# A change to a kernel

A Trainium2 kernel in raw Bass. Each change is traced through the code before it is run; then its result is given, and at the end why.

## The inputs

The reference program's inputs, by name, type and shape:

~~~text
x: float32 [4, 256, 256]
fside_BxSxS_0: float32 [4, 256, 256]
cond_512: float32 [4, 64]
L0_cond_w: float32 [256]
L0_cond_u: float32 [256]
L0_ffn_A: float32 [8, 64, 256]
L0_ffn_Bw: float32 [8, 256, 64]
L0_ffn_Wg: float32 [8, 256]
L1_cond_w: float32 [256]
L1_cond_u: float32 [256]
L1_ffn_w1: float32 [1024, 256]
L1_ffn_b1: float32 [1024]
L1_ffn_w2: float32 [256, 1024]
L1_ffn_b2: float32 [256]
~~~

## The kernel

This version passes the check below. Parts that the changes do not touch are left out, as marked.

~~~python
from contextlib import ExitStack
import concourse.bass as bass
from concourse import mybir
ALU = mybir.AluOpType
ACT = mybir.ActivationFunctionType
F32 = mybir.dt.float32
F32R = mybir.dt.float32r
BF16 = mybir.dt.bfloat16
U32 = mybir.dt.uint32
AX_X = mybir.AxisListType.X
P = 128
EXP30 = 1.0686474581524463e13
def adaln_ffn_kernel(nc, x, fside, cond, w_l0, u_l0, A, Bw, Wg, w_l1, u_l1, w1, b1, w2, b2, out):
    NB, T, C = x.shape
    NE, R, _ = A.shape
    DFF = w1.shape[0]
    TD = cond.shape[1]
    NC = C // P
    NT = T // P
    NI = NB * NT
    ER = NE * R
    NM = ER // P
    NF = DFF // P
    NJ = NF // 2
    NV = 4 * NC
    LAYERS = 2
    EXTRA_SCALE = 4.0
    assert NC == 2 and NT == 2 and ER == 512 and NF == 8 and NB == 4
    with ExitStack() as ctx:
        def sb(name, shape, dt=F32, where=ctx):
            return where.enter_context(nc.sbuf_tensor(name, shape, dt))
        def sem(name):
            return ctx.enter_context(nc.semaphore(name))
        bank = [ctx.enter_context(nc.psum_tensor(f"bank{k}", [P, 512], F32)) for k in range(8)]
        ident = sb("ident", [P, P])
        identb = sb("identb", [P, P], BF16)
# ... lines 37 to 42 left out
        decay = sb("decay", [P, LAYERS, NC, NB])
        one_less_d2 = sb("one_less_d2", [P, LAYERS, NC, NB])
        b2_all = sb("b2_all", [P, C])
        x_nat = sb("x_nat", [P, NI, C])
        FT = sb("FT", [P, NB, NC, T])
        vs = sb("vs", [P, NB, NC, T])
        kv = sb("kv", [P, NB, NC, 2, T])
        euk = sb("euk", [P, NB, NC, T])
        scan1 = sb("scan1", [P, NB, NC, 2, T])
        nd = [sb(f"nd{l}", [P, NB, NC, 2, T]) for l in range(LAYERS)]
# ... lines 53 to 56 left out
        AT = sb("AT", [P, NC, ER])
        BT = sb("BT", [P, NM, C])
        w1T = sb("w1T", [P, NC, DFF], F32R)
        w2T = sb("w2T", [P, NF, C], F32R)
# ... lines 61 to 70 left out
        grec = sb("grec", [P, NI])
        mask = sb("mask", [P, 2 * NT, P], BF16)
        mask_rows = sb("mask_rows", [P, 2, T], BF16)
        hm = sb("hm", [P, 2, NM, T])
        h32 = sb("h32", [P, NF, T])
        outb = sb("outb", [P, 2, C])
# ... lines 77 to 92 left out
        x1b = sb("x1b", [P, NI, C])
        def per(kind, n):
            return [sem(f"{kind}_{k}") for k in range(n)]
        F_loaded, x_loaded = per("F_loaded", NB), per("x_loaded", NB)
        b1_loaded, b1T_ready = sem("b1_loaded"), sem("b1T_ready")
        vec_loaded, cond_loaded, b2_loaded = sem("vec_loaded"), sem("cond_loaded"), sem("b2_loaded")
        Wg_loaded, A_loaded, B_loaded = sem("Wg_loaded"), sem("A_loaded"), sem("B_loaded")
        w_loaded = per("w_loaded", 2)
        consts_ready, identb_ready = sem("consts_ready"), sem("identb_ready")
        FT_psum, xT_psum = sem("FT_psum"), sem("xT_psum")
        vec_psum, vecs_ready = sem("vec_psum"), sem("vecs_ready")
        small_dve, small_act, decay_ready = sem("small_dve"), sem("small_act"), sem("decay_ready")
        ek_exp, ekv_ready = sem("ek_exp"), sem("ekv_ready")
        ek_ready, vs_ready, qsig_ready = sem("ek_ready"), sem("vs_ready"), sem("qsig_ready")
        FT_ready, sig_ready = sem("FT_ready"), sem("sig_ready")
        euk_ready = per("euk_ready", LAYERS)
        fwd_done, scaled, bwd_done = per("fwd_done", LAYERS), per("scaled", LAYERS), per("bwd_done", LAYERS)
        clip_ready = per("clip_ready", LAYERS)
        den_ready, eukv_ready, num_ready = per("den_ready", LAYERS), per("eukv_ready", LAYERS), per("num_ready", LAYERS)
        ln_done, rec_ready = per("ln_done", LAYERS), per("rec_ready", LAYERS)
        dr_ready, q_ready, ratio_ready = per("dr_ready", LAYERS), per("q_ready", LAYERS), per("ratio_ready", LAYERS)
        Wg_psum, A_psum, B_psum = sem("Wg_psum"), sem("A_psum"), sem("B_psum")
        WgT_ready, AT_ready, BT_ready = sem("WgT_ready"), sem("AT_ready"), sem("BT_ready")
        wsum_ready, wtot_psum, thr_ready = sem("wsum_ready"), sem("wtot_psum"), sem("thr_ready")
# ... lines 117 to 120 left out
        max_ready, negmax_ready, idx_ready = sem("max_ready"), sem("negmax_ready"), sem("idx_ready")
        mask_ready, gsum_ready, grec_ready = sem("mask_ready"), sem("gsum_ready"), sem("grec_ready")
        hm_ready, mask_psum, mask_copied = sem("hm_ready"), sem("mask_psum"), sem("mask_copied")
        y_psum, x1_ready, x1b_ready = sem("y_psum"), sem("x1_ready"), sem("x1b_ready")
        x1T_psum, tanh_ready, xin_ready = sem("x1T_psum"), sem("tanh_ready"), sem("xin_ready")
        xhi_ready, xlo_ready = sem("xhi_ready"), sem("xlo_ready")
        g_psum, h32_ready, hhi_ready, hlo_ready = sem("g_psum"), sem("h32_ready"), sem("hhi_ready"), per("hlo_ready", NJ)
        o_psum, out_ready = sem("o_psum"), sem("out_ready")
        out_stored = per("out_stored", 2)
        F_bank = [0, 1, 7, 0]
        x_bank = [2, 3, 4, 5]
        A_bank, B_bank = [1, 2], [3, 4]
        WT_BANK = 7
        x1T_bank = [6, 7]
        MASK_BANK, H_BANK, Y_BANK, MISC_BANK = 0, 2, 4, 6
        VEC_AT, WG_AT, B1_AT, LOGIT_AT = 0, 32, 64, 128
        def chunked(k):
            return bank[k][:, :].rearrange("p (c t) -> p c t", c=NC)
        def in_turn(eng, done, b):
            if b:
                eng.wait_ge(done, b)
        def scale_wait(eng, l, b, c):
            eng.wait_ge(decay_ready, 4)
            eng.wait_ge(fwd_done[l], 2 * NC * b + 2 * (c + 1))
            in_turn(eng, scaled[l], NC * b + c)
        def scale_by(eng, l, b, c):
            scale_wait(eng, l, b, c)
            part = scan1[:, b, c, :, 0:T - 1]
            eng.tensor_scalar(part, part, one_less_d2[:, l, c, b:b + 1], 1.0, ALU.mult, ALU.mult).then_inc(scaled[l], 1)
        def scale_values(eng, b):
            eng.wait_ge(FT_ready, b + 1)
            eng.wait_ge(small_dve, 4)
            in_turn(eng, vs_ready, b)
            eng.tensor_scalar(vs[:, b], FT[:, b], out_scale[:, b:b + 1], 1.0, ALU.mult, ALU.mult).then_inc(vs_ready, 1)
        def times_values(eng, b):
            eng.wait_ge(vs_ready, b + 1)
            eng.wait_ge(ek_ready, b + 1)
            in_turn(eng, ekv_ready, b)
            eng.tensor_tensor(kv[:, b, :, 0, :], kv[:, b, :, 1, :], vs[:, b], ALU.mult).then_inc(ekv_ready, 1)
        def add_b2(eng, i):
            eng.wait_ge(b2_loaded, 16)
            eng.wait_ge(x1_ready, i + 1)
            in_turn(eng, x1b_ready, i)
            eng.tensor_tensor(x1b[:, i], x_nat[:, i], b2_all[:, :], ALU.add).then_inc(x1b_ready, 1)
        def clip_euk(eng, l, b):
            eng.wait_ge(euk_ready[l], NC * b + NC)
            in_turn(eng, clip_ready[l], b)
            eng.tensor_scalar(euk[:, b], euk[:, b], EXP30, None, ALU.min).then_inc(clip_ready[l], 1)
        def add_den(eng, l, b):
            eng.wait_ge(clip_ready[l], b + 1)
            eng.wait_ge(bwd_done[l], 2 * NC * (b + 1))
            in_turn(eng, den_ready[l], b)
            den = nd[l][:, b, :, 1, :]
            eng.tensor_tensor(den, euk[:, b], den, ALU.add).then_inc(den_ready[l], 1)
        def times_v(eng, l, b):
            eng.wait_ge(den_ready[l], b + 1)
            in_turn(eng, eukv_ready[l], b)
            if eng is nc.vector and b == 0:
                eng.scalar_tensor_tensor(euk[:, b], euk[:, b], out_scale[:, b:b + 1], FT[:, b], ALU.mult, ALU.mult).then_inc(eukv_ready[l], 1)
            else:
                eng.wait_ge(vs_ready, b + 1)
                eng.tensor_tensor(euk[:, b], euk[:, b], vs[:, b], ALU.mult).then_inc(eukv_ready[l], 1)
        def add_num(eng, l, b):
            num = nd[l][:, b, :, 0, :]
            eng.wait_ge(bwd_done[l], 2 * NC * (b + 1))
            eng.wait_ge(eukv_ready[l], b + 1)
            in_turn(eng, num_ready[l], b)
            eng.tensor_tensor(num, num, euk[:, b], ALU.add).then_inc(num_ready[l], 1)
        def den_times_rec(eng, l, b):
            eng.wait_ge(rec_ready[l], b + 1)
            in_turn(eng, dr_ready[l], b)
            eng.tensor_tensor(scan1[:, b, :, 1, :], nd[l][:, b, :, 1, :], scan1[:, b, :, 0, :], ALU.mult).then_inc(dr_ready[l], 1)
        def num_times_rec(eng, l, b):
            num = nd[l][:, b, :, 0, :]
            eng.wait_ge(rec_ready[l], b + 1)
            eng.wait_ge(num_ready[l], b + 1)
            in_turn(eng, q_ready[l], b)
            eng.tensor_tensor(num, num, scan1[:, b, :, 0, :], ALU.mult).then_inc(q_ready[l], 1)
        def times_sigmoid(eng, b):
            num = nd[0][:, b, :, 0, :]
            eng.wait_ge(q_ready[0], b + 1)
            eng.wait_ge(sig_ready, b + 1)
            in_turn(eng, qsig_ready, b)
            eng.tensor_tensor(num, num, sig[:, b], ALU.mult).then_inc(qsig_ready, 1)
        def xin_low(eng, b):
            eng.wait_ge(xhi_ready, b + 1)
            if b >= 2:
                eng.wait_ge(g_psum, NJ * (b - 1))
            in_turn(eng, xlo_ready, b)
            eng.tensor_tensor(xin_lo[:, b % 2], sig[:, b], xin_hi[:, b % 2].bitcast(F32), ALU.subtract).then_inc(xlo_ready, 1)
        def h_low(eng, b, j):
            eng.wait_ge(hhi_ready, NJ * b + j + 1)
            if b >= 2:
                eng.wait_ge(o_psum, NT * (b - 1))
            eng.tensor_tensor(h_lo[:, b % 2, 2 * j:2 * j + 2], h32[:, 2 * j:2 * j + 2], h_hi[:, b % 2, 2 * j:2 * j + 2].bitcast(F32),
                              ALU.subtract).then_inc(hlo_ready[j], 1)
        block = ctx.enter_context(nc.Block())
        @block.sync
        def _(sp):
            F_tiles = fside.rearrange("b (n p) c -> b p n c", p=P)
            x_tiles = x.rearrange("b (n p) c -> b p n c", p=P)
            sp.dma_start(F_nat[:, 0], F_tiles[0]).then_inc(F_loaded[0], 16)
            sp.dma_start(cond_all[:, :, :].rearrange("p b d -> p (b d)"),
                         cond.rearrange("b d -> (b d)").rearrange("(a n) -> a n", a=1).broadcast_to([P, NB * TD])).then_inc(cond_loaded, 16)
            for b in range(NB):
                sp.dma_start(x_nat[:, NT * b:NT * (b + 1)], x_tiles[b]).then_inc(x_loaded[b], 16)
            sp.dma_start(F_nat[:, 1], F_tiles[1]).then_inc(F_loaded[1], 16)
            sp.dma_start(Wg_nat[:, :], Wg).then_inc(Wg_loaded, 16)
            sp.dma_start(b1_rows[:, :], b1.rearrange("(c p) -> c p", p=P)).then_inc(b1_loaded, 16)
            sp.dma_start(A_nat[:, :, :], A.rearrange("e r c -> (e r) c").rearrange("(m p) c -> p m c", p=P)).then_inc(A_loaded, 16)
            for c in range(NC):
                sp.dma_start(B_nat[:, c], Bw[:, c * P:(c + 1) * P, :].rearrange("e o r -> o e r")).then_inc(B_loaded, 16)
            for b in range(2, NB):
                sp.dma_start(F_nat[:, b], F_tiles[b]).then_inc(F_loaded[b], 16)
            sp.dma_start(w1_nat[:, :, :], w1.rearrange("(n p) c -> p n c", p=P)).then_inc(w_loaded[0], 16)
            sp.dma_start(w2_nat[:, :, :], w2.rearrange("(n p) f -> p n f", p=P)).then_inc(w_loaded[1], 16)
            sp.dma_start(b2_all[:, :], b2.rearrange("(a n) -> a n", a=1).broadcast_to([P, C])).then_inc(b2_loaded, 16)
            out_tiles = out.rearrange("b (n p) c -> (b n) p c", p=P)
            for i in range(NI):
                sp.wait_ge(out_ready, i + 1)
                sp.dma_start(out_tiles[i], outb[:, i % 2]).then_inc(out_stored[i % 2], 16)
            for k in range(2):
                sp.wait_ge(out_stored[k], 16 * NI // 2)
        @block.gpsimd
        def _(pool):
# ... lines 246 to 306 left out
        def _(act):
            act.preload_act_table_set("natural_log_exp_and_others")
            def load_rows(k, v):
                act.dma_start(vec_rows[NC * k:NC * (k + 1), :], v.rearrange("(c p) -> c p", p=P)).then_inc(vec_loaded, 16)
# ... lines 311 to 314 left out
            def cond_exp():
                act.wait_ge(small_dve, 1)
                act.activation(tf[:, 1], tf[:, 0], ACT.Exp, scale=-1.0).then_inc(small_act, 1)
            def decay_exps():
                act.wait_ge(vecs_ready, 1)
                wcols = vecs[:, 0:4 * NC].rearrange("p (l k c) -> p l k c", l=LAYERS, k=2)[:, :, 0, :]
                act.activation(edecay[:, :, :], wcols, ACT.Exp).then_inc(small_act, 1)
                act.wait_ge(small_act, 2)
                act.activation(edecay[:, :, :], edecay[:, :, :], ACT.Exp, scale=-1.0).then_inc(small_act, 1)
            def exps_F(b):
                act.wait_ge(FT_psum, b + 1)
                act.activation(kv[:, b, :, 1, :], chunked(F_bank[b]), ACT.Exp).then_inc(ek_exp, 1)
                act.activation(FT[:, b], chunked(F_bank[b]), ACT.Copy).then_inc(FT_ready, 1)
            def exps_uF(l, b):
                act.wait_ge(vecs_ready, 1)
                act.wait_ge(FT_ready, b + 1)
                if l:
                    act.wait_ge(num_ready[l - 1], b + 1)
                for c in range(NC):
                    at = NC * (2 * l + 1) + c
                    act.activation(euk[:, b, c], FT[:, b, c], ACT.Exp, bias=vecs[:, at:at + 1]).then_inc(euk_ready[l], 1)
            def scale(l, b, c):
                scale_wait(act, l, b, c)
                part = scan1[:, b, c, :, 0:T - 1]
                act.activation(part, part, ACT.Copy, scale=one_less_d2[:, l, c, b:b + 1]).then_inc(scaled[l], 1)
            def reciprocal(l, b):
                act.wait_ge(den_ready[l], b + 1)
                rec = scan1[:, b, :, 0, :]
                act.activation(rec, nd[l][:, b, :, 1, :], ACT.Ln).then_inc(ln_done[l], 1)
                act.wait_ge(ln_done[l], b + 1)
                act.activation(rec, rec, ACT.Exp, scale=-1.0).then_inc(rec_ready[l], 1)
            def sigmoids():
                act.preload_act_table_set("sigmoid_and_others")
                for b in range(NB):
                    act.wait_ge(xT_psum, b + 1)
                    act.activation(sig[:, b], chunked(x_bank[b]), ACT.Sigmoid).then_inc(sig_ready, 1)
                act.preload_act_table_set("natural_log_exp_and_others")
            def gate_exp(b):
                act.wait_ge(negmax_ready, b + 1)
                for i in range(NT * b, NT * (b + 1)):
                    act.activation(gexp[:, i], logits[:, i], ACT.Exp, bias=negmax[:, i:i + 1], accum_out=gsum[:, i:i + 1]).then_inc(gsum_ready, 1)
            def copy_mask(b):
                act.wait_ge(mask_psum, b + 1)
                if b >= 2:
                    act.wait_ge(hm_ready, 2 * (b - 1))
                act.activation(mask_rows[:, b % 2], bank[MASK_BANK + b % 2][:, 0:P].bitcast(BF16), ACT.Copy).then_inc(mask_copied, 1)
            def evacuate_Wg():
                act.wait_ge(Wg_psum, 1)
                act.activation(b1T[:, :], bank[MISC_BANK][:, B1_AT:B1_AT + NF], ACT.Copy).then_inc(b1T_ready, 1)
                act.activation(WgT[:, :, :].rearrange("p c e -> p (c e)"), bank[MISC_BANK][:, WG_AT:WG_AT + NC * NE], ACT.Copy).then_inc(WgT_ready, 1)
            def evacuate_A(c):
                act.wait_ge(A_psum, c + 1)
                act.activation(AT[:, c], bank[A_bank[c]][:, :], ACT.Copy).then_inc(AT_ready, 1)
            def evacuate_B(k):
                act.wait_ge(B_psum, k + 1)
                act.activation(BT[:, 2 * k:2 * k + 2].rearrange("p m o -> p (m o)"), bank[B_bank[k]][:, :], ACT.Copy,
                               scale=EXTRA_SCALE).then_inc(BT_ready, 1)
            def abs_sum(k):
                act.wait_ge(w_loaded[k], 16)
                if k:
                    act.wait_ge(wsum_ready, k)
                flat = (w1_nat if k == 0 else w2_nat)[:, :, :].rearrange("p a b -> p (a b)")
                act.activation(h32[:, :, :].rearrange("p f t -> p (f t)"), flat, ACT.Abs, accum_out=wsum[:, k:k + 1]).then_inc(wsum_ready, 1)
            def evacuate_wT(k):
                act.wait_ge(qT_psum, k + 1)
                if k < 4:
                    dst = w1T[:, k // 2, 4 * P * (k % 2):4 * P * (k % 2 + 1)]
                else:
                    dst = w2T[:, 2 * (k - 4):2 * (k - 4) + 2].rearrange("p f d -> p (f d)")
                act.activation(dst, bank[WT_BANK][:, :], ACT.Copy, scale=0.5 if k < 4 else 1.0).then_inc(wT_ready, 1)
            def tanh(b):
                act.wait_ge(x1T_psum, b + 1)
                act.wait_ge(ratio_ready[0], b + 1)
                act.activation(sig[:, b], chunked(x1T_bank[b % 2]), ACT.Tanh, scale=0.5).then_inc(tanh_ready, 1)
            def xin_high(b):
                act.wait_ge(xin_ready, b + 1)
                if b >= 2:
                    act.wait_ge(g_psum, NJ * (b - 1))
                act.activation(xin_hi[:, b % 2], sig[:, b], ACT.Copy).then_inc(xhi_ready, 1)
            def gelus(b, j):
                act.wait_ge(b1T_ready, 1)
                act.wait_ge(g_psum, NJ * b + j + 1)
                if b:
                    act.wait_ge(hlo_ready[j], b)
                for f in (2 * j, 2 * j + 1):
                    act.activation(h32[:, f], bank[j][:, (f % 2) * T:(f % 2 + 1) * T], ACT.Gelu,
                                   bias=b1T[:, f:f + 1]).then_inc(h32_ready, 1)
            def h_high(b, j):
                act.wait_ge(h32_ready, NF * b + 2 * j + 2)
                if b == 0:
                    act.wait_ge(qT_psum, 8)
                elif b >= 2:
                    act.wait_ge(o_psum, NT * (b - 1))
                act.activation(h_hi[:, b % 2, 2 * j:2 * j + 2], h32[:, 2 * j:2 * j + 2], ACT.Copy).then_inc(hhi_ready, 1)
            exps_F(0)
            cond_exp()
# ... lines 411 to 507 left out
        def _(dve):
            dve.wait_ge(cond_loaded, 16)
            dve.tensor_reduce(tf[:, 0], cond_all[:, :, :], AX_X, ALU.add).then_inc(small_dve, 1)
            dve.wait_ge(consts_ready, 2)
            dve.tensor_copy(identb[:, :], ident[:, :]).then_inc(identb_ready, 1)
            dve.tensor_scalar(minus_identb[:, :], ident[:, :], -1.0, None, ALU.mult).then_inc(identb_ready, 1)
            def vectors():
                dve.wait_ge(vec_psum, 1)
                dve.tensor_copy(vecs[:, :], bank[MISC_BANK][:, VEC_AT:VEC_AT + NV]).then_inc(vecs_ready, 1)
            def scales():
                dve.wait_ge(small_act, 1)
                dve.tensor_scalar(tf[:, 1], tf[:, 1], 1.0, None, ALU.add).then_inc(small_dve, 1)
                dve.wait_ge(small_dve, 2)
                dve.reciprocal(tf[:, 2], tf[:, 1]).then_inc(small_dve, 1)
                dve.wait_ge(small_dve, 3)
                dve.tensor_scalar(out_scale[:, :], tf[:, 2], -0.2, -0.8, ALU.mult, ALU.add).then_inc(small_dve, 1)
                dve.tensor_scalar(tf[:, 0], tf[:, 2], 0.5, 0.5, ALU.mult, ALU.add).then_inc(small_dve, 1)
            def decays():
                dve.wait_ge(small_dve, 5)
                dve.wait_ge(small_act, 3)
                for l in range(LAYERS):
                    for c in range(NC):
                        dve.tensor_scalar(decay[:, l, c], tf[:, 0], edecay[:, l, c:c + 1], None, ALU.mult).then_inc(small_dve, 1)
                dve.wait_ge(small_dve, 9)
                flat = "p l c b -> p (l c b)"
                dve.scalar_tensor_tensor(one_less_d2[:, :, :, :].rearrange(flat), decay[:, :, :, :].rearrange(flat), -1.0,
                                         decay[:, :, :, :].rearrange(flat), ALU.mult, ALU.mult).then_inc(decay_ready, 3)
                dve.wait_ge(decay_ready, 3)
                dve.tensor_scalar(one_less_d2[:, :, :, :].rearrange(flat), one_less_d2[:, :, :, :].rearrange(flat), 1.0, None,
                                  ALU.add).then_inc(decay_ready, 1)
            def keys_values(b):
                dve.wait_ge(ek_exp, b + 1)
                dve.wait_ge(FT_ready, b + 1)
                dve.tensor_scalar(kv[:, b, :, 1, :], kv[:, b, :, 1, :], EXP30, None, ALU.min).then_inc(ek_ready, 1)
                if b == 0:
                    dve.wait_ge(ek_ready, 1)
                    dve.scalar_tensor_tensor(kv[:, b, :, 0, :], kv[:, b, :, 1, :], out_scale[:, b:b + 1], FT[:, b], ALU.mult,
                                             ALU.mult).then_inc(ekv_ready, 1)
            def forward(l, b, c):
                dve.wait_ge(ekv_ready, b + 1)
                dve.wait_ge(ek_ready, b + 1)
                if l:
                    dve.wait_ge(ratio_ready[0], b + 1)
                for q in range(2):
                    dve.tensor_tensor_scan(scan1[:, b, c, q], decay[:, l, c, b:b + 1].broadcast_to([P, T]), kv[:, b, c, q],
                                           0.0, ALU.mult, ALU.add).then_inc(fwd_done[l], 1)
            def backward(l, b, c):
                dve.wait_ge(scaled[l], NC * b + c + 1)
                for q in (1, 0):
                    dve.tensor_tensor_scan(nd[l][:, b, c, q, ::-1], decay[:, l, c, b:b + 1].broadcast_to([P, T]),
                                           scan1[:, b, c, q, ::-1], 0.0, ALU.mult, ALU.add).then_inc(bwd_done[l], 1)
            def ratio(l, b):
                dve.wait_ge(dr_ready[l], b + 1)
                if l == 0:
                    dve.wait_ge(qsig_ready, b + 1)
                else:
                    dve.wait_ge(q_ready[l], b + 1)
                num = nd[l][:, b, :, 0, :]
                dve.scalar_tensor_tensor(num, scan1[:, b, :, 1, :], 2.0, num, ALU.subtract, ALU.mult).then_inc(ratio_ready[l], 1)
            def gate(b):
                both = slice(NT * b, NT * (b + 1))
                dve.wait_ge(logits_psum, b + 1)
                dve.tensor_copy(logits[:, both].rearrange("p n e -> p (n e)"), bank[MISC_BANK][:, LOGIT_AT:LOGIT_AT + NT * NE]).then_inc(logits_ready, 1)
                dve.wait_ge(logits_ready, b + 1)
                for i in range(NT * b, NT * (b + 1)):
# ... lines 573 to 581 left out
                for i in range(NT * b, NT * (b + 1)):
                    dve.tensor_scalar(mask[:, i % (2 * NT)], expert_of[:, :], idx8[:, i, 0:1], None, ALU.is_equal).then_inc(mask_ready, 1)
            def probability(b):
                both = slice(NT * b, NT * (b + 1))
                dve.wait_ge(gsum_ready, NT * (b + 1))
                dve.reciprocal(grec[:, both], gsum[:, both]).then_inc(grec_ready, 1)
            def select_expert(b, k):
                dve.wait_ge(h_psum, 2 * b + k + 1)
                dve.wait_ge(mask_copied, b + 1)
                if b >= 2:
                    dve.wait_ge(y_psum, NT * (b - 1))
                dve.tensor_tensor(hm[:, b % 2, 2 * k:2 * k + 2], bank[H_BANK + k][:, :].rearrange("p (m t) -> p m t", m=2),
                                  mask_rows[:, b % 2].rearrange("p (a t) -> p a t", a=1).broadcast_to([P, 2, T]), ALU.mult).then_inc(hm_ready, 1)
            def residual(i):
                dve.wait_ge(y_psum, i + 1)
                dve.wait_ge(x_loaded[i // NT], 16)
                dve.wait_ge(grec_ready, i // NT + 1)
                dve.scalar_tensor_tensor(x_nat[:, i], bank[Y_BANK + i % 2][:, 0:C], grec[:, i:i + 1], x_nat[:, i],
                                         ALU.mult, ALU.add).then_inc(x1_ready, 1)
            def thresholds():
                dve.wait_ge(wtot_psum, 1)
                dve.tensor_scalar(thr[:, 0], bank[WT_BANK][:, 0:2], 1.0 / (DFF * C), 0.7, ALU.mult, ALU.mult).then_inc(thr_ready, 1)
                dve.wait_ge(thr_ready, 1)
                dve.tensor_scalar(thr[:, 1], thr[:, 0], -1.0, None, ALU.mult).then_inc(thr_ready, 1)
            def negatives(k):
                dve.wait_ge(thr_ready, 2)
                if k:
                    dve.wait_ge(qT_psum, 4)
                flat_w = (w1_nat if k == 0 else w2_nat)[:, :, :].rearrange("p a b -> p (a b)")
                dve.tensor_scalar(neg_part[:, :], flat_w, thr[:, 1, k:k + 1], None, ALU.is_le).then_inc(neg_ready, 1)
            def positives(k):
                dve.wait_ge(thr_ready, 2)
                flat_w = (w1_nat if k == 0 else w2_nat)[:, :, :].rearrange("p a b -> p (a b)")
                flat_pos = (pos1 if k == 0 else pos2)[:, :, :].rearrange("p a b -> p (a b)")
                dve.tensor_scalar(flat_pos, flat_w, thr[:, 0, k:k + 1], None, ALU.is_ge).then_inc(pos_ready, 1)
            def ffn_input(b):
                dve.wait_ge(tanh_ready, b + 1)
                dve.wait_ge(ratio_ready[1], b + 1)
                dve.scalar_tensor_tensor(sig[:, b], sig[:, b], 1.0, nd[1][:, b, :, 0, :], ALU.add, ALU.mult).then_inc(xin_ready, 1)
            def result(i):
                dve.wait_ge(o_psum, i + 1)
                dve.wait_ge(x1b_ready, i + 1)
                if i >= 2:
                    dve.wait_ge(out_stored[i % 2], 16 * (i // 2))
                dve.tensor_tensor(outb[:, i % 2], bank[Y_BANK + i % 2][:, 0:C], x1b[:, i], ALU.add).then_inc(out_ready, 1)
            scales()
            scale_values(dve, 0)
            vectors()
            keys_values(0)
            clip_euk(dve, 0, 0)
            decays()
            forward(0, 0, 0)
            forward(0, 0, 1)
            scale_by(dve, 0, 0, 0)
# ... lines 636 to 715 left out
            ffn_input(1)
            ratio(1, 2)
            add_b2(dve, 1)
            forward(1, 3, 0)
            add_b2(dve, 2)
            residual(5)
            forward(1, 3, 1)
            backward(1, 3, 0)
            residual(6)
            ffn_input(2)
            residual(7)
            h_low(dve, 0, 2)
            backward(1, 3, 1)
            xin_low(dve, 2)
            add_den(dve, 1, 3)
            h_low(dve, 1, 0)
            add_b2(dve, 5)
            add_b2(dve, 6)
            h_low(dve, 1, 1)
            result(0)
# ... lines 736 to 749 left out
            result(4)
            h_low(dve, 3, 2)
            h_low(dve, 3, 3)
            result(5)
            result(6)
            result(7)
        @block.tensor
        def _(pe):
            pe.wait_ge(consts_ready, 2)
            def keep_warm(done, count, n):
                if done is None:
                    into = WT_BANK
                else:
                    into = x_bank[3]
                    pe.wait_ge(sig_ready, NB)
                    pe.wait_ge(done, count)
                for _ in range(n):
                    pe.transpose(bank[into][:, 0:P], ident[:, :], ident[:, :])
            def transpose_vectors():
                pe.wait_ge(vec_loaded, 16 * 4)
                pe.transpose(bank[MISC_BANK][:, VEC_AT:VEC_AT + NV], vec_rows[:, :], ident[0:NV, 0:NV]).then_inc(vec_psum, 1)
            def transpose_F(b):
                pe.wait_ge(F_loaded[b], 16)
                if b == 3:
                    pe.wait_ge(FT_ready, 1)
                for c in range(NC):
                    for n in range(NT):
                        mm = pe.transpose(bank[F_bank[b]][:, c * T + n * P:c * T + (n + 1) * P],
                                          F_nat[:, b, n, c * P:(c + 1) * P], ident[:, :])
                mm.then_inc(FT_psum, 1)
            def transpose_x(b):
                pe.wait_ge(x_loaded[b], 16)
                for c in range(NC):
                    for n in range(NT):
                        mm = pe.transpose(bank[x_bank[b]][:, c * T + n * P:c * T + (n + 1) * P],
                                          x_nat[:, NT * b + n, c * P:(c + 1) * P], ident[:, :])
                mm.then_inc(xT_psum, 1)
            def transpose_Wg():
                pe.wait_ge(Wg_loaded, 16)
                pe.wait_ge(vecs_ready, 1)
                for c in range(NC):
                    mm = pe.transpose(bank[MISC_BANK][:, WG_AT + NE * c:WG_AT + NE * (c + 1)], Wg_nat[:, c * P:(c + 1) * P], ident[0:NE, 0:NE])
                pe.wait_ge(b1_loaded, 16)
                mm = pe.transpose(bank[MISC_BANK][:, B1_AT:B1_AT + NF], b1_rows[:, :], ident[0:NF, 0:NF])
                mm.then_inc(Wg_psum, 1)
            def transpose_A(c):
                pe.wait_ge(A_loaded, 16)
                if c == 0:
                    pe.wait_ge(FT_ready, 2)
                else:
                    pe.wait_ge(sig_ready, 1)
                for m in range(NM):
                    mm = pe.transpose(bank[A_bank[c]][:, m * P:(m + 1) * P], A_nat[:, m, c * P:(c + 1) * P], ident[:, :])
                mm.then_inc(A_psum, 1)
            def transpose_B(k):
                pe.wait_ge(B_loaded, 16 * NC)
                pe.wait_ge(sig_ready, k + 2)
                for m in (2 * k, 2 * k + 1):
                    for o in range(NC):
                        at = (m % 2) * C + o * P
                        mm = pe.transpose(bank[B_bank[k]][:, at:at + P], B_nat[:, o].rearrange("p e r -> p (e r)")[:, m::NM], ident[:, :])
                mm.then_inc(B_psum, 1)
            def gate_logits(b):
                pe.wait_ge(ratio_ready[0], b + 1)
                if b == 0:
                    pe.wait_ge(WgT_ready, 1)
                else:
                    pe.wait_ge(logits_ready, b)
                for n in range(NT):
                    at = LOGIT_AT + NE * n
                    for c in range(NC):
                        mm = pe.matmul(bank[MISC_BANK][:, at:at + NE], nd[0][:, b, c, 0, n * P:(n + 1) * P], WgT[:, c],
                                       start=(c == 0), stop=(c == NC - 1))
                mm.then_inc(logits_psum, 1)
            def expert_in(b, k):
                pe.wait_ge(ratio_ready[0], b + 1)
                if b == 0:
                    pe.wait_ge(AT_ready, NC)
                    pe.wait_ge(BT_ready, 1)
                else:
                    pe.wait_ge(hm_ready, 2 * (b - 1) + k + 1)
                for m in (2 * k, 2 * k + 1):
                    for c in range(NC):
                        mm = pe.matmul(bank[H_BANK + k][:, (m % 2) * T:(m % 2 + 1) * T], AT[:, c, m::NM],
                                       nd[0][:, b, c, 0, :], start=(c == 0), stop=(c == NC - 1))
                mm.then_inc(h_psum, 1)
            def transpose_mask(b):
                pe.wait_ge(mask_ready, NT * (b + 1))
                pe.wait_ge(identb_ready, 1)
                if b == 0:
                    pe.wait_ge(FT_ready, NB)
                elif b == 1:
                    pe.wait_ge(AT_ready, 1)
                else:
                    pe.wait_ge(mask_copied, b - 1)
                for n in range(NT):
                    mm = pe.transpose(bank[MASK_BANK + b % 2][:, 0:P].bitcast(BF16)[:, n * P:(n + 1) * P], mask[:, NT * (b % 2) + n], identb[:, :])
                mm.then_inc(mask_psum, 1)
            def expert_out(i):
                b, n = divmod(i, NT)
                pe.wait_ge(hm_ready, 2 * (b + 1))
                if i == 0:
                    pe.wait_ge(BT_ready, 2)
                if i == 1:
                    pe.wait_ge(sig_ready, NB)
                if i >= 2:
                    pe.wait_ge(x1_ready, i - 1)
                for m in range(NM):
                    mm = pe.matmul(bank[Y_BANK + i % 2][:, 0:C], hm[:, b % 2, m, n * P:(n + 1) * P], BT[:, m],
                                   start=(m == 0), stop=(m == NM - 1))
                mm.then_inc(y_psum, 1)
            def weight_totals():
                pe.wait_ge(wsum_ready, 2)
                pe.wait_ge(consts_ready, 3)
                pe.wait_ge(FT_ready, 3)
                pe.matmul(bank[WT_BANK][:, 0:2], ones[:, :], wsum[:, :], start=True, stop=True).then_inc(wtot_psum, 1)
            def transpose_weights(k):
                pe.wait_ge(pos_ready, k // 4 + 1)
# ... lines 868 to 871 left out
                for s in range(4):
# ... lines 873 to 881 left out
                    mm = pe.matmul(into, neg_part[:, at:at + P], minus_identb[:, :], start=False, stop=True)
                mm.then_inc(qT_psum, 1)
            def transpose_x1(b):
                pe.wait_ge(x1_ready, NT * (b + 1))
                if b == 0:
                    pe.wait_ge(logits_ready, NB)
                elif b == 1:
                    pe.wait_ge(wT_ready, 8)
                else:
                    pe.wait_ge(tanh_ready, b - 1)
                for c in range(NC):
                    for n in range(NT):
                        mm = pe.transpose(bank[x1T_bank[b % 2]][:, c * T + n * P:c * T + (n + 1) * P],
                                          x_nat[:, NT * b + n, c * P:(c + 1) * P], ident[:, :])
                mm.then_inc(x1T_psum, 1)
            def hidden(b, j):
                pe.wait_ge(xlo_ready, b + 1)
                if b == 0:
                    pe.wait_ge(hm_ready, 2 * NB)
                    pe.wait_ge(wT_ready, 4)
                else:
                    pe.wait_ge(h32_ready, NF * (b - 1) + 2 * j + 2)
                for f in (2 * j, 2 * j + 1):
                    for c in range(NC):
                        for part in (xin_hi, xin_lo):
                            mm = pe.matmul(bank[j][:, (f % 2) * T:(f % 2 + 1) * T], w1T[:, c, f * P:(f + 1) * P],
                                           part[:, b % 2, c], start=(c == 0 and part is xin_hi),
                                           stop=(c == NC - 1 and part is xin_lo))
                mm.then_inc(g_psum, 1)
            def ffn_out(i):
                b, n = divmod(i, NT)
                if i < 2:
                    pe.wait_ge(x1_ready, NI)
                    pe.wait_ge(wT_ready, 8)
                else:
                    pe.wait_ge(out_ready, i - 1)
                for f in range(NF):
                    pe.wait_ge(hlo_ready[f // 2], b + 1)
                    for part in (h_hi, h_lo):
                        mm = pe.matmul(bank[Y_BANK + n][:, 0:C], part[:, b % 2, f, n * P:(n + 1) * P], w2T[:, f],
                                       start=(f == 0 and part is h_hi), stop=(f == NF - 1 and part is h_lo))
                mm.then_inc(o_psum, 1)
            keep_warm(None, 0, 8)
            transpose_F(0)
            transpose_x(0)
            transpose_vectors()
            transpose_x(1)
            transpose_x(2)
            transpose_x(3)
            transpose_F(1)
            transpose_Wg()
            transpose_F(2)
            transpose_B(0)
            transpose_F(3)
            keep_warm(fwd_done[0], 2, 8)
            keep_warm(bwd_done[0], 4, 8)
            keep_warm(bwd_done[0], 2, 8)
            transpose_A(0)
            transpose_B(1)
            transpose_A(1)
            keep_warm(fwd_done[0], 8, 6)
            keep_warm(fwd_done[0], 10, 4)
            keep_warm(fwd_done[0], 12, 8)
            weight_totals()
            gate_logits(0)
            keep_warm(bwd_done[0], 10, 6)
# ... lines 948 to 976 left out
            transpose_x1(0)
            expert_in(3, 1)
            expert_out(4)
            transpose_x1(1)
            expert_out(5)
            expert_out(6)
            hidden(0, 0)
            hidden(0, 1)
            hidden(0, 2)
            hidden(0, 3)
            transpose_x1(2)
            hidden(1, 0)
            expert_out(7)
            hidden(1, 1)
            transpose_x1(3)
            hidden(1, 2)
            hidden(1, 3)
            ffn_out(0)
            hidden(2, 0)
            ffn_out(1)
            hidden(2, 1)
            hidden(2, 2)
# ... lines 999 to 1009 left out
_INS = ['x', 'fside_BxSxS_0', 'cond_512', 'L0_cond_w', 'L0_cond_u', 'L0_ffn_A', 'L0_ffn_Bw', 'L0_ffn_Wg',
        'L1_cond_w', 'L1_cond_u', 'L1_ffn_w1', 'L1_ffn_b1', 'L1_ffn_w2', 'L1_ffn_b2']
_OUTS = [((4, 256, 256), 'float32')]
def kernel(**inputs):
# ... lines 1014 to 1019 left out
    for name in _INS:
        a = _np.ascontiguousarray(inputs[name])
        arrays[f"in_{name}_dram"] = a
        args.append(nc.dram_tensor(f"in_{name}_dram", a.shape, _mybir.dt.from_np(a.dtype), kind="ExternalInput").ap())
    for i, (shape, dtype) in enumerate(_OUTS):
        dt = _mybir.dt.from_np(_np.dtype(dtype))
        args.append(nc.dram_tensor(f"out_{i}_dram", shape, dt, kind="ExternalOutput").ap())
# ... lines 1027 to 1030 left out
~~~

## The check

Each version is built for the chip and then run in the instruction-level simulator with its race detector on. The run must end, and the outputs must be finite and agree with the reference within bounds. A version can fail by a data race, a semaphore race, a deadlock, NaN or inf, wrong values, a read of memory that it has not written, or a refusal by the build. The simulator fills memory that was never written with NaN and refuses most reads of bytes that still belong to an earlier tile. The race detector takes semaphore waits and drains, with what follows from them, as order. Queue order serves between TensorE's matmuls and transposes, except in the row-tile case below; on another engine it does not order a compute instruction's write after an earlier compute instruction's read, whatever the distance. It also counts as data races, when nothing orders them, two engines on one PSUM bank and 32-partition quadrant, reads included; two matmuls from different row tiles of one tiling mode into one bank and quadrant; and two Pool instructions in which different Q7 cores both read or both write the same 16 partitions, the cores being counted from each operand's start partition. A wait on an engine's compute instruction covers its earlier compute instructions. Most reads of SBUF or PSUM bytes last written under another tensor's name are refused, padding included.

## Change 1, to the kernel above

~~~diff
--- before.py
+++ after.py
@@ -102,6 +102,7 @@
         FT_psum, xT_psum = sem("FT_psum"), sem("xT_psum")
         vec_psum, vecs_ready = sem("vec_psum"), sem("vecs_ready")
         small_dve, small_act, decay_ready = sem("small_dve"), sem("small_act"), sem("decay_ready")
+        decay_psum = sem("decay_psum")
         ek_exp, ekv_ready = sem("ek_exp"), sem("ekv_ready")
         ek_ready, vs_ready, qsig_ready = sem("ek_ready"), sem("vs_ready"), sem("qsig_ready")
         FT_ready, sig_ready = sem("FT_ready"), sem("sig_ready")
@@ -128,12 +129,17 @@
         o_psum, out_ready = sem("o_psum"), sem("out_ready")
         out_stored = per("out_stored", 2)
         F_bank = [0, 1, 7, 0]
-        x_bank = [2, 3, 4, 5]
+        x_bank = [2, 3, 4, 2]
         A_bank, B_bank = [1, 2], [3, 4]
         WT_BANK = 7
         x1T_bank = [6, 7]
-        MASK_BANK, H_BANK, Y_BANK, MISC_BANK = 0, 2, 4, 6
+        MASK_BANK, H_BANK, MISC_BANK = 0, 2, 6
+        y_bank, g_bank, o_bank = [4, 1], [2, 3, 0, 1], [4, 5]
         VEC_AT, WG_AT, B1_AT, LOGIT_AT = 0, 32, 64, 128
+        DECAY_BANK, DECAY_AT = 5, 480
+        WARM_BANK = 1
+        ND = LAYERS * NC * NB
+        decay_ps = bank[DECAY_BANK][:, DECAY_AT:DECAY_AT + ND].rearrange("p (l c b) -> p l c b", l=LAYERS, c=NC)
         def chunked(k):
             return bank[k][:, :].rearrange("p (c t) -> p c t", c=NC)
         def in_turn(eng, done, b):
@@ -357,7 +363,7 @@
                 act.wait_ge(mask_psum, b + 1)
                 if b >= 2:
                     act.wait_ge(hm_ready, 2 * (b - 1))
-                act.activation(mask_rows[:, b % 2], bank[MASK_BANK + b % 2][:, 0:P].bitcast(BF16), ACT.Copy).then_inc(mask_copied, 1)
+                act.activation(mask_rows[:, b % 2], bank[MASK_BANK][:, 0:P].bitcast(BF16), ACT.Copy).then_inc(mask_copied, 1)
             def evacuate_Wg():
                 act.wait_ge(Wg_psum, 1)
                 act.activation(b1T[:, :], bank[MISC_BANK][:, B1_AT:B1_AT + NF], ACT.Copy).then_inc(b1T_ready, 1)
@@ -397,7 +403,7 @@
                 if b:
                     act.wait_ge(hlo_ready[j], b)
                 for f in (2 * j, 2 * j + 1):
-                    act.activation(h32[:, f], bank[j][:, (f % 2) * T:(f % 2 + 1) * T], ACT.Gelu,
+                    act.activation(h32[:, f], bank[g_bank[j]][:, (f % 2) * T:(f % 2 + 1) * T], ACT.Gelu,
                                    bias=b1T[:, f:f + 1]).then_inc(h32_ready, 1)
             def h_high(b, j):
                 act.wait_ge(h32_ready, NF * b + 2 * j + 2)
@@ -532,6 +538,7 @@
                 flat = "p l c b -> p (l c b)"
                 dve.scalar_tensor_tensor(one_less_d2[:, :, :, :].rearrange(flat), decay[:, :, :, :].rearrange(flat), -1.0,
                                          decay[:, :, :, :].rearrange(flat), ALU.mult, ALU.mult).then_inc(decay_ready, 3)
+                dve.tensor_copy(bank[DECAY_BANK][:, DECAY_AT:DECAY_AT + ND], decay[:, :, :, :].rearrange(flat)).then_inc(decay_psum, 1)
                 dve.wait_ge(decay_ready, 3)
                 dve.tensor_scalar(one_less_d2[:, :, :, :].rearrange(flat), one_less_d2[:, :, :, :].rearrange(flat), 1.0, None,
                                   ALU.add).then_inc(decay_ready, 1)
@@ -544,17 +551,18 @@
                     dve.scalar_tensor_tensor(kv[:, b, :, 0, :], kv[:, b, :, 1, :], out_scale[:, b:b + 1], FT[:, b], ALU.mult,
                                              ALU.mult).then_inc(ekv_ready, 1)
             def forward(l, b, c):
+                dve.wait_ge(decay_psum, 1)
                 dve.wait_ge(ekv_ready, b + 1)
                 dve.wait_ge(ek_ready, b + 1)
                 if l:
                     dve.wait_ge(ratio_ready[0], b + 1)
                 for q in range(2):
-                    dve.tensor_tensor_scan(scan1[:, b, c, q], decay[:, l, c, b:b + 1].broadcast_to([P, T]), kv[:, b, c, q],
+                    dve.tensor_tensor_scan(scan1[:, b, c, q], decay_ps[:, l, c, b:b + 1].broadcast_to([P, T]), kv[:, b, c, q],
                                            0.0, ALU.mult, ALU.add).then_inc(fwd_done[l], 1)
             def backward(l, b, c):
                 dve.wait_ge(scaled[l], NC * b + c + 1)
                 for q in (1, 0):
-                    dve.tensor_tensor_scan(nd[l][:, b, c, q, ::-1], decay[:, l, c, b:b + 1].broadcast_to([P, T]),
+                    dve.tensor_tensor_scan(nd[l][:, b, c, q, ::-1], decay_ps[:, l, c, b:b + 1].broadcast_to([P, T]),
                                            scan1[:, b, c, q, ::-1], 0.0, ALU.mult, ALU.add).then_inc(bwd_done[l], 1)
             def ratio(l, b):
                 dve.wait_ge(dr_ready[l], b + 1)
@@ -596,7 +604,7 @@
                 dve.wait_ge(y_psum, i + 1)
                 dve.wait_ge(x_loaded[i // NT], 16)
                 dve.wait_ge(grec_ready, i // NT + 1)
-                dve.scalar_tensor_tensor(x_nat[:, i], bank[Y_BANK + i % 2][:, 0:C], grec[:, i:i + 1], x_nat[:, i],
+                dve.scalar_tensor_tensor(x_nat[:, i], bank[y_bank[i % 2]][:, 0:C], grec[:, i:i + 1], x_nat[:, i],
                                          ALU.mult, ALU.add).then_inc(x1_ready, 1)
             def thresholds():
                 dve.wait_ge(wtot_psum, 1)
@@ -623,7 +631,7 @@
                 dve.wait_ge(x1b_ready, i + 1)
                 if i >= 2:
                     dve.wait_ge(out_stored[i % 2], 16 * (i // 2))
-                dve.tensor_tensor(outb[:, i % 2], bank[Y_BANK + i % 2][:, 0:C], x1b[:, i], ALU.add).then_inc(out_ready, 1)
+                dve.tensor_tensor(outb[:, i % 2], bank[o_bank[i % 2]][:, 0:C], x1b[:, i], ALU.add).then_inc(out_ready, 1)
             scales()
             scale_values(dve, 0)
             vectors()
@@ -722,8 +730,8 @@
             forward(1, 3, 1)
             backward(1, 3, 0)
             residual(6)
+            residual(7)
             ffn_input(2)
-            residual(7)
             h_low(dve, 0, 2)
             backward(1, 3, 1)
             xin_low(dve, 2)
@@ -756,12 +764,12 @@
         @block.tensor
         def _(pe):
             pe.wait_ge(consts_ready, 2)
-            def keep_warm(done, count, n):
+            def keep_warm(done, count, n, warm_after_A=True):
                 if done is None:
                     into = WT_BANK
                 else:
-                    into = x_bank[3]
-                    pe.wait_ge(sig_ready, NB)
+                    into = WARM_BANK
+                    pe.wait_ge(AT_ready if warm_after_A else FT_ready, 1 if warm_after_A else 2)
                     pe.wait_ge(done, count)
                 for _ in range(n):
                     pe.transpose(bank[into][:, 0:P], ident[:, :], ident[:, :])
@@ -779,6 +787,8 @@
                 mm.then_inc(FT_psum, 1)
             def transpose_x(b):
                 pe.wait_ge(x_loaded[b], 16)
+                if b == 3:
+                    pe.wait_ge(sig_ready, 1)
                 for c in range(NC):
                     for n in range(NT):
                         mm = pe.transpose(bank[x_bank[b]][:, c * T + n * P:c * T + (n + 1) * P],
@@ -797,7 +807,7 @@
                 if c == 0:
                     pe.wait_ge(FT_ready, 2)
                 else:
-                    pe.wait_ge(sig_ready, 1)
+                    pe.wait_ge(sig_ready, NB)
                 for m in range(NM):
                     mm = pe.transpose(bank[A_bank[c]][:, m * P:(m + 1) * P], A_nat[:, m, c * P:(c + 1) * P], ident[:, :])
                 mm.then_inc(A_psum, 1)
@@ -838,12 +848,10 @@
                 pe.wait_ge(identb_ready, 1)
                 if b == 0:
                     pe.wait_ge(FT_ready, NB)
-                elif b == 1:
-                    pe.wait_ge(AT_ready, 1)
                 else:
-                    pe.wait_ge(mask_copied, b - 1)
+                    pe.wait_ge(mask_copied, b)
                 for n in range(NT):
-                    mm = pe.transpose(bank[MASK_BANK + b % 2][:, 0:P].bitcast(BF16)[:, n * P:(n + 1) * P], mask[:, NT * (b % 2) + n], identb[:, :])
+                    mm = pe.transpose(bank[MASK_BANK][:, 0:P].bitcast(BF16)[:, n * P:(n + 1) * P], mask[:, NT * (b % 2) + n], identb[:, :])
                 mm.then_inc(mask_psum, 1)
             def expert_out(i):
                 b, n = divmod(i, NT)
@@ -851,11 +859,11 @@
                 if i == 0:
                     pe.wait_ge(BT_ready, 2)
                 if i == 1:
-                    pe.wait_ge(sig_ready, NB)
+                    pe.wait_ge(AT_ready, 1)
                 if i >= 2:
                     pe.wait_ge(x1_ready, i - 1)
                 for m in range(NM):
-                    mm = pe.matmul(bank[Y_BANK + i % 2][:, 0:C], hm[:, b % 2, m, n * P:(n + 1) * P], BT[:, m],
+                    mm = pe.matmul(bank[y_bank[i % 2]][:, 0:C], hm[:, b % 2, m, n * P:(n + 1) * P], BT[:, m],
                                    start=(m == 0), stop=(m == NM - 1))
                 mm.then_inc(y_psum, 1)
             def weight_totals():
@@ -897,14 +905,19 @@
             def hidden(b, j):
                 pe.wait_ge(xlo_ready, b + 1)
                 if b == 0:
-                    pe.wait_ge(hm_ready, 2 * NB)
                     pe.wait_ge(wT_ready, 4)
+                    if j < 2:
+                        pe.wait_ge(hm_ready, 2 * NB)
+                    elif j == 2:
+                        pe.wait_ge(mask_copied, NB)
+                    else:
+                        pe.wait_ge(x1_ready, NI)
                 else:
                     pe.wait_ge(h32_ready, NF * (b - 1) + 2 * j + 2)
                 for f in (2 * j, 2 * j + 1):
                     for c in range(NC):
                         for part in (xin_hi, xin_lo):
-                            mm = pe.matmul(bank[j][:, (f % 2) * T:(f % 2 + 1) * T], w1T[:, c, f * P:(f + 1) * P],
+                            mm = pe.matmul(bank[g_bank[j]][:, (f % 2) * T:(f % 2 + 1) * T], w1T[:, c, f * P:(f + 1) * P],
                                            part[:, b % 2, c], start=(c == 0 and part is xin_hi),
                                            stop=(c == NC - 1 and part is xin_lo))
                 mm.then_inc(g_psum, 1)
@@ -913,12 +926,14 @@
                 if i < 2:
                     pe.wait_ge(x1_ready, NI)
                     pe.wait_ge(wT_ready, 8)
+                    if n == 1:
+                        pe.wait_ge(bwd_done[1], 2 * NC * NB)
                 else:
                     pe.wait_ge(out_ready, i - 1)
                 for f in range(NF):
                     pe.wait_ge(hlo_ready[f // 2], b + 1)
                     for part in (h_hi, h_lo):
-                        mm = pe.matmul(bank[Y_BANK + n][:, 0:C], part[:, b % 2, f, n * P:(n + 1) * P], w2T[:, f],
+                        mm = pe.matmul(bank[o_bank[n]][:, 0:C], part[:, b % 2, f, n * P:(n + 1) * P], w2T[:, f],
                                        start=(f == 0 and part is h_hi), stop=(f == NF - 1 and part is h_lo))
                 mm.then_inc(o_psum, 1)
             keep_warm(None, 0, 8)
@@ -927,15 +942,15 @@
             transpose_vectors()
             transpose_x(1)
             transpose_x(2)
+            transpose_F(1)
             transpose_x(3)
-            transpose_F(1)
             transpose_Wg()
             transpose_F(2)
             transpose_B(0)
             transpose_F(3)
-            keep_warm(fwd_done[0], 2, 8)
-            keep_warm(bwd_done[0], 4, 8)
-            keep_warm(bwd_done[0], 2, 8)
+            keep_warm(fwd_done[0], 2, 8, False)
+            keep_warm(bwd_done[0], 4, 8, False)
+            keep_warm(bwd_done[0], 2, 8, False)
             transpose_A(0)
             transpose_B(1)
             transpose_A(1)
@@ -983,10 +998,10 @@
             hidden(0, 0)
             hidden(0, 1)
             hidden(0, 2)
+            expert_out(7)
             hidden(0, 3)
             transpose_x1(2)
             hidden(1, 0)
-            expert_out(7)
             hidden(1, 1)
             transpose_x1(3)
             hidden(1, 2)
~~~

### Trace

1. The diff, hunk by hunk.
 - New semaphore `decay_psum`.
 - Bank map: `x_bank[3]` 5→2; `y_bank` [4,1]; `g_bank` [2,3,0,1]; `o_bank` [4,5]; masks only in bank 0; decay copy in bank 5, columns 480–495; `WARM_BANK` 1.
 - `copy_mask` reads bank 0 only; `gelus` reads `g_bank[j]`.
 - `decays` copies `decay` to PSUM; `forward` waits for it; both scans read `decay_ps`.
 - `residual` reads `y_bank`; `result` reads `o_bank`; `residual(7)` moves ahead of `ffn_input(2)`.
 - `keep_warm` takes a flag and new waits; `transpose_x(3)` waits `sig_ready` 1; `transpose_A(1)` waits `sig_ready` 4.
 - `transpose_mask(b)` waits `mask_copied` b; `expert_out(1)` waits `AT_ready` 1; `hidden(0, j)` has waits by j; `ffn_out(1)` waits `bwd_done[1]` 16.
 - On TensorE, `transpose_F(1)` moves ahead of `transpose_x(3)`, the first three warmers take `False`, and `expert_out(7)` moves ahead of `hidden(0, 3)`.

2. Is the decay copy legal and written before use? ND is 2·2·4 = 16, so 480+16 = 496 fits 512 fp32 columns. The Trainium skill's PSUM page allows VectorE 4-byte writes to PSUM and at most one tensor input from it. Each scan has `decay_ps` in PSUM and `kv` or `scan1` in SBUF, so one. The copy follows `dve.wait_ge(small_dve, 9)`: 1+1+1+2 before `decays`, then four, gives nine, so every `decay` write has finished. `forward` waits `decay_psum` 1; `backward` follows through `scaled` and `fwd_done`. The step-0 broadcast keeps shape [P, T]. Written before read on every path.

3. Does anything else touch bank 5 while scans read it? The old users were x block 3, the warmers and odd Y. They now use banks 2, 1, and 1 or 5. The only TensorE writers left are odd `ffn_out`. `ffn_out(1)` waits `bwd_done[1]` 16, which is 4 batches × 2 chunks × 2 scans, hence all layer-1 scans; layer 0 and the forward scans precede on VectorE and are covered. `ffn_out(3)` waits `out_ready` 2 and `ffn_out(7)` waits 6, each after the previous odd `result` read. The first matmul has `start`, so its old bits do not matter. Clear.

4. Bank 2 now holds x blocks 0 and 3. `transpose_x(3)` waits `sig_ready` 1, the ScalarE read of block 0. `transpose_A(1)` then waits 4, the read of block 3. `expert_in(0,0)` waits `AT_ready` 2. `hidden(0,0)` waits `hm_ready` 8, after the last read by `select_expert`. Bank 3 goes x1, B0, H, g with `sig_ready` 2, `BT_ready` 1, `hm_ready` 8.

5. Can `transpose_x(3)` stop TensorE for ever? It needs the first sigmoid, which needs `xT_psum` 1 from an earlier instruction. The later sigmoid(3) needs `xT_psum` 4, which follows once the first has run. `transpose_F(1)` is now in front, so an `exps_F(1)` ahead of `sigmoids()` would be served. A cycle would need ScalarE to wait, directly or through another engine, for TensorE work behind `transpose_x(3)`, as `exps_F(2)` or `evacuate_Wg` do, before `sigmoids()`; that order is in the part left out (lines 411 to 507) and is not guessed. The printed lines show no cycle.

6. Bank 1: F1, warmers, A0, warmers, odd Y, g of j=3. The `False` warmers wait `FT_ready` 2, which covers the Exp and Copy reads of F1. `transpose_A(0)` follows them on TensorE with no other reader. Later warmers wait `AT_ready` 1, as does `expert_out(1)`. Could a warmer overwrite odd Y before `residual` reads it? Formerly both were bank 5 and now both are bank 1, with their mutual order unchanged; the calls in lines 948 to 976 are left out. `expert_out(3)` waits `x1_ready` 2, `expert_out(7)` waits 6, each after the prior odd read. No printed line produces the overwrite.

7. The waits removed from `keep_warm`: `sig_ready` 4 formerly also stood before `transpose_A(0)`, `transpose_B(1)` and `transpose_A(1)`. `transpose_B(1)` has its own `sig_ready` 3 for bank 4, `transpose_A(1)` its 4, and bank 1 no longer depends on sigmoids. Every consumer still has a guard.

8. Bank 0: F0, F3, masks, g of j=2. `transpose_mask(0)` waits `FT_ready` 4. Mask 1 waits `mask_copied` 1, mask 2 waits 2, mask 3 waits 3, so each follows the ScalarE read of the previous one. `hidden(0,2)` waits `mask_copied` 4. Does mask 3 wait in a ring? `copy_mask(2)` needs `hm_ready` 2, from `expert_in(0, ·)` and copy 0, not from mask 3. The exact TensorE order there is left out, but the data dependency has no loop.

9. Bank 4: x2, B1, even Y, even o. `transpose_B(1)` waits `sig_ready` 3, `expert_out(0)` waits `BT_ready` 2, `ffn_out(0)` waits `x1_ready` 8, `ffn_out(2)` waits `out_ready` 1. These hold at the first trip and at `ffn_out(6)` with 5.

10. The moved calls: `hidden(0,3)` waits `x1_ready` 8, thus `residual(7)`, thus `expert_out(7)`. That call now precedes it and waits `x1_ready` 6, which `residual(5)` supplies. Had `residual(7)` stayed behind `ffn_input(2)`, the latter would need `tanh_ready` 3, from `transpose_x1(2)` behind `hidden(0,3)`: a ring. The move breaks it. Ahead of `residual(7)` VectorE does `ffn_input(1)` (`transpose_x1(1)`, earlier), `residual(5)`, `residual(6)` and `backward(1,3,0)`. The last needs a scale of layer 1; its only loop would be a ScalarE order with `gelus(0,3)` ahead of that scale, left out of the print.

11. Does `ffn_out(1)` waiting 16 form a ring? `backward(1,3,1)` follows `ffn_input(2)` and `h_low(0,2)`. The first needs `transpose_x1(2)`, the second `hidden(0,2)`, both earlier on TensorE than `ffn_out(1)`. No ring there.

12. `gelus` and `hidden` use the same `g_bank[j]`. Reuse at b=1, j=3 waits `h32_ready` 8, at b=3, j=3 waits 24, the reads of the batch before. `result` and `ffn_out` agree on `o_bank`, `residual` and `expert_out` on `y_bank`. Values are the same fp32 bits as before, so numerics do not move.

13. Weighing: no fault was found. The riskiest new access is TensorE writing bank 5 beside the scans' decay reads, ordered by `pe.wait_ge(bwd_done[1], 2 * NC * NB)`. The residual risk is a deadlock through the ScalarE order that is not printed, at `transpose_x(3)` or `hidden(0,3)`. The forecast is a pass.

Verdict before the run: it passes the check (chance of passing: 82 in 100).

### Result

The version passed the check. It also gave the right result on a Trainium2 chip.

## Why change 1 passed

A near version failed with a data race:

~~~text
PsumBankConflict: PSUM bank conflict (core 0): PE WRITE(bank5) and the earlier DVE READ(bank5) both use PSUM bank 5, partitions 0-31, and nothing orders them: the earlier instruction is DVE instruction #28 and engine PE is only synchronized with DVE instructions through #21.
[cut]
~~~

From that version to this one (the hunks that bear on the fault; 10 others are left out):

~~~diff
--- before.py
+++ after.py
@@ -134,8 +134,9 @@
         WT_BANK = 7
         x1T_bank = [6, 7]
-        MASK_BANK, H_BANK, Y_BANK, MISC_BANK = 0, 2, 4, 6
+        MASK_BANK, H_BANK, MISC_BANK = 0, 2, 6
+        y_bank, g_bank, o_bank = [4, 1], [2, 3, 0, 1], [4, 5]
         VEC_AT, WG_AT, B1_AT, LOGIT_AT = 0, 32, 64, 128
         DECAY_BANK, DECAY_AT = 5, 480
-        WARM_BANK = 5
+        WARM_BANK = 1
         ND = LAYERS * NC * NB
         decay_ps = bank[DECAY_BANK][:, DECAY_AT:DECAY_AT + ND].rearrange("p (l c b) -> p l c b", l=LAYERS, c=NC)
@@ -764,10 +765,10 @@
         def _(pe):
             pe.wait_ge(consts_ready, 2)
-            def keep_warm(done, count, n):
+            def keep_warm(done, count, n, warm_after_A=True):
                 if done is None:
                     into = WT_BANK
                 else:
                     into = WARM_BANK
-                    pe.wait_ge(sig_ready, NB)
+                    pe.wait_ge(AT_ready if warm_after_A else FT_ready, 1 if warm_after_A else 2)
                     pe.wait_ge(done, count)
                 for _ in range(n):
@@ -861,9 +860,9 @@
                     pe.wait_ge(BT_ready, 2)
                 if i == 1:
-                    pe.wait_ge(sig_ready, NB)
+                    pe.wait_ge(AT_ready, 1)
                 if i >= 2:
                     pe.wait_ge(x1_ready, i - 1)
                 for m in range(NM):
-                    mm = pe.matmul(bank[Y_BANK + i % 2][:, 0:C], hm[:, b % 2, m, n * P:(n + 1) * P], BT[:, m],
+                    mm = pe.matmul(bank[y_bank[i % 2]][:, 0:C], hm[:, b % 2, m, n * P:(n + 1) * P], BT[:, m],
                                    start=(m == 0), stop=(m == NM - 1))
                 mm.then_inc(y_psum, 1)
@@ -923,4 +927,6 @@
                     pe.wait_ge(x1_ready, NI)
                     pe.wait_ge(wT_ready, 8)
+                    if n == 1:
+                        pe.wait_ge(bwd_done[1], 2 * NC * NB)
                 else:
                     pe.wait_ge(out_ready, i - 1)
@@ -943,7 +949,7 @@
             transpose_B(0)
             transpose_F(3)
-            keep_warm(fwd_done[0], 2, 8)
-            keep_warm(bwd_done[0], 4, 8)
-            keep_warm(bwd_done[0], 2, 8)
+            keep_warm(fwd_done[0], 2, 8, False)
+            keep_warm(bwd_done[0], 4, 8, False)
+            keep_warm(bwd_done[0], 2, 8, False)
             transpose_A(0)
             transpose_B(1)
~~~

The easiest break is bank 5. Both scans now read `decay_ps` there through layer 1, so any TensorE write to that bank must be ordered against them. The checker counts two engines on one bank and quadrant. The Trainium skill's PSUM page says that a different address in the same bank and quadrant still collides, so columns 480–495 against 0–127 do not help.

The near version kept `WARM_BANK = 5` and wrote odd Y there too. Its message names a TensorE write to bank 5 against VectorE read #28, with TensorE synchronized only through #21. Likely this is a first warmer. Counting the printed VectorE instructions from 1 and leaving waits out, the second scan of `forward(0, 0, 0)` is #21, which `keep_warm(fwd_done[0], 2, 8)` waits for. #28 falls in calls left out.

Here `WARM_BANK = 1` and `y_bank` `[4, 1]` take both writers out of bank 5. The one left, odd `ffn_out`, first passes `pe.wait_ge(bwd_done[1], 2 * NC * NB)`: 16, the last scan, with all earlier VectorE work. In bank 1 the early warmers wait for `FT_ready` 2, the later ones for `AT_ready` 1.

The trace in hindsight. The forecast was right. Step 3 decided it: it listed bank 5's former writers and recounted the 16 scans. Step 10 is false in "its only loop would be a ScalarE order with gelus(0,3)": `tanh(2)` ahead of that scale would close one too, since it needs `transpose_x1(2)`, issued behind `hidden(0,3)`. The ring it names for `residual(7)` behind `ffn_input(2)` is real in the code (not run). Steps 5, 6, 8, 10 and 11 leaned on orders that are left out; the run settles that these do not hang and that no warmer conflicts with an odd Y read. Step 13 chose the `ffn_out` wait as riskiest, while the near version's message points likely at the warmers, which step 3 had cleared.

To carry over. When an operand moves into a PSUM bank that stays live for many instructions, list every access by another engine to that bank in the operand's 32-partition quadrants, whatever the columns, reads and throwaway warm-up transposes included, and check that each has moved out or is ordered against the operand's write and reads. Then check the same for the bank that takes them in.
